# A change to a kernel

A Trainium2 kernel in raw Bass. Each change is traced through the code before it is run; then its result is given, and at the end why.

## The inputs

From the reference program:

~~~python
kernel_name = 'mk_vit_tower_cls_d1_tok_img768_r4_720362'
~~~

The reference program's inputs, by name, type and shape:

~~~text
x: float32 [16, 3, 96, 96]
cls_tok: float32 [1, 1, 192]
L0_tok_W_emb: float32 [768, 192]
L0_tok_b_emb: float32 [192]
L0_tok_pos_embedding: float32 [1, 37, 192]
L0_tok_cls_token: float32 [1, 1, 192]
L0_attn_qkv_w: float32 [576, 192]
L0_attn_out_w: float32 [192, 192]
L0_attn_anchor_q: float32 [1, 12, 192]
L0_attn_w_local: float32 []
L0_attn_w_stride: float32 []
L0_attn_w_global: float32 []
L0_ffn_Wg: float32 [192, 8]
L0_ffn_W1: float32 [8, 192, 768]
L0_ffn_b1: float32 [8, 768]
L0_ffn_W2: float32 [8, 768, 192]
L0_ffn_b2: float32 [8, 192]
~~~

## The kernel

This version passes the check below. Parts that the changes do not touch are left out, as marked.

~~~python
from contextlib import ExitStack
import numpy as np
# ... lines 3 to 9 stand in the diff
ACT = mybir.ActivationFunctionType
AX = mybir.AxisListType
IMAGES = 16
CH, SIDE, PATCH = 3, 96, 16
GRID = SIDE // PATCH
D = 192
SEQ = GRID * GRID + 2
TOK = IMAGES * SEQ
PER = 3
GTOK = PER * SEQ
GROUPS = -(-IMAGES // PER)
# ... lines 21 to 25 left out
TW = 2 * HD
# ... lines 27 to 30 left out
KCH = CH * PATCH * PATCH // 128
E, DF = 8, 768
FCH = DF // 128
TOP = 2
SLOTS = 128
REGION = -(-TOK // SLOTS)
EXTRA = (TOP * TOK - 1) // SLOTS
# ... lines 38 to 53 stand in the diff
ROWS = IMAGES * GRID
def group(g):
    n = min(PER, IMAGES - PER * g)
# ... lines 57 to 77 left out
_at = 0
# ... lines 79 to 85 stand in the diff
        p, n = CONSTS[name]
# ... lines 87 to 108 left out
    put("number", np.concatenate([np.arange(128)[:, None] + np.arange(GROUPS) * GTOK,
                                  np.arange(128)[:, None] + TOK], 1))
    put("repeat", np.arange(SEQ)[:, None] == (np.arange(GTOK) % SEQ)[None, :])
# ... lines 112 to 123 stand in the diff
                return stack.enter_context(nc.sbuf_tensor(name, shape, dt))
            return sb
        def sem(name):
            return ctx.enter_context(nc.semaphore(name))
# ... lines 128 to 134 stand in the diff
        rstd = sb("rstd", [GTOK, GROUPS])
        epsv = sb("epsv", [GTOK, 2])
        shift = sb("shift", [GTOK, GROUPS, 2])
        ones = sb("ones", [128, 256])
        lead = sb("lead", [1, 1])
        row = sb("row", [GTOK, GROUPS, TOP, ROW])
        blank = sb("blank", [SLOTS, ROW])
# ... lines 142 to 148 stand in the diff
        logit = sb("logit", [GTOK, GROUPS, E])
# ... lines 150 to 153 left out
        both = sb("both", [GTOK, GROUPS, E])
        run = sb("run", [GTOK, GROUPS + 1, E])
        pick = sb("pick", [GTOK, TOP, E])
# ... lines 157 to 168 stand in the diff
        aqT = sb("aqT", [HA, 2, HH, HD])
# ... lines 170 to 184 left out
        sb = pool(emb)
        ximg = sb("ximg", [ROWS, CH, PATCH, SIDE])
        xr = sb("xr", [ROWS, GRID, CH * PATCH, PATCH])
        qkvw = sb("qkvw", [HALF, 6, D])
# ... lines 189 to 195 stand in the diff
        qkexp = sb("qkexp", [GTOK, 2 * D])
# ... lines 197 to 210 left out
        w2_ahead.close()
# ... lines 212 to 218 stand in the diff
        full = sb("full", [1, E, REGION - 1])
        tiles = sb("tiles", [1, 4, E])
# ... lines 221 to 233 stand in the diff
        ident = const("ident")
        blk = const("blk")
# ... lines 236 to 241 left out
        before = const("before")
        ident_in = sem("ident_in")
        consts_in = sem("consts_in")
# ... lines 245 to 250 left out
        wv_in = sem("wv_in")
# ... lines 252 to 262 stand in the diff
        added = sem("added")
        xs_in = [sem(f"xs_in{i}") for i in range(NS)]
        out_done = sem("out_done")
# ... lines 266 to 285 left out
        pe_combine_turned = sem("pe_combine_turned")
# ... lines 287 to 293 stand in the diff
        dv_eps = sem("dv_eps")
        dv_posb_zero = sem("dv_posb_zero")
        dv_class_zero = sem("dv_class_zero")
# ... lines 297 to 315 left out
        dv_combine = sem("dv_combine")
# ... lines 317 to 326 stand in the diff
        ac_anchor_exp = sem("ac_anchor_exp")
# ... lines 328 to 344 left out
        ac_heads = sem("ac_heads")
# ... lines 346 to 370 stand in the diff
        def image_rows(c, wh):
# ... lines 372 to 375 left out
        def turned(u):
            return ps[u % 4][:, 0:3 * ROWS].rearrange("p (w i b) -> p w i b", w=3, b=IMAGES)
        def xhat_bank(g):
# ... lines 379 to 385 stand in the diff
            engine.wait_ge(pe_weights_turned, 6)
# ... lines 387 to 392 stand in the diff
        def _(sp):
            for c in range(CH):
                if c == CH - 1:
                    sp.dma_start(wemb[:], w_emb.rearrange("(k p) c -> p k c", p=128)).then_inc(wemb_in, 16)
# ... lines 397 to 403 stand in the diff
            sp.dma_start(posb[1:2, :], cls0.rearrange("a b d -> (a b) d")).then_inc(pos_in, 16)
            sp.dma_start(posb[2:SEQ, :], b_emb.partition_broadcast(SEQ - 2)).then_inc(pos_in, 16)
# ... lines 406 to 408 left out
            sp.dma_start(b2s[:], b2).then_inc(wg_in, 16)
# ... lines 410 to 441 stand in the diff
                    source = sent[j * REGION]
                else:
# ... lines 444 to 473 stand in the diff
                for _ in range(count):
                    pe.matmul(bank[:, 0:128], ones[:, 0:128], ones[:, 0:128], start=True, stop=True)
# ... lines 476 to 478 left out
            def turn_patches(k):
                for wh in range(2):
# ... lines 481 to 487 left out
                    for w in range(3):
                        last = pe.transpose(ps[u % 4][:, w * ROWS:(w + 1) * ROWS],
                                            xr[:, 3 * wh + w, 8 * k:8 * k + 8, :].rearrange("p y x -> p (y x)"),
                                            ident[0:ROWS, 0:ROWS])
# ... lines 492 to 498 stand in the diff
            def first_parts(k):
                if k == 0:
                    pe.wait_ge(wemb_in, 16)
                    pe.wait_ge(dv_class_zero, 1)
# ... lines 503 to 515 left out
            pe.wait_ge(consts_in, 16)
# ... lines 517 to 551 left out
            def xhat_turn(g):
                t0, n, _ = group(g)
# ... lines 554 to 567 left out
            def project_qkv(g):
                t0, n, _ = group(g)
# ... lines 570 to 588 left out
            def project_out(g):
                t0, n, _ = group(g)
# ... lines 591 to 595 left out
            def outputs(g, i):
                t0, n, imgs = group(g)
# ... lines 598 to 611 left out
                for kind in range(2):
                    for b in range(imgs):
                        cols = slice(b * SEQ, (b + 1) * SEQ)
                        for r in range(PAIRS):
                            rows = slice(TW * r, TW * (r + 1))
# ... lines 617 to 621 left out
            def key_sums(g):
                t0, n, _ = group(g)
# ... lines 624 to 632 left out
            def turn_keys(g):
                t0, n, imgs = group(g)
# ... lines 635 to 641 left out
            def turn_queries(g):
                t0, n, imgs = group(g)
# ... lines 644 to 659 left out
            def through_anchors(g):
                t0, n, imgs = group(g)
# ... lines 662 to 687 left out
            def scores(g, i):
                t0, n, _ = group(g)
# ... lines 690 to 700 left out
                for r in range(PAIRS):
                    rows = slice(TW * r, TW * (r + 1))
# ... lines 703 to 705 left out
            def from_anchors(g):
                t0, n, _ = group(g)
# ... lines 708 to 712 left out
            def x2_turn(g):
                t0, n, _ = group(g)
# ... lines 715 to 722 left out
            def logits(g):
                t0, n, _ = group(g)
# ... lines 725 to 729 left out
            def places(g):
                t0, n, _ = group(g)
# ... lines 732 to 747 left out
            def output_biases(gs):
# ... lines 749 to 754 left out
                for g in gs:
                    t0, n, _ = group(g)
                    pe.matmul(ps[(6, 7, 4)[g // 2]][0:n, (g % 2) * 256:(g % 2) * 256 + D], cT[:, t0:t0 + n], b2s[:],
                              start=True, stop=True).then_inc(pe_out_bias, 1)
            for t in range(GROUPS + 5):
# ... lines 760 to 812 left out
                if t == 0:
                    turn_anchors()
# ... lines 815 to 820 stand in the diff
            pe.matmul(ps[0][0:1, 0:E], ones[0:GTOK, 0:1], run[:, GROUPS, :], start=True, stop=True).then_inc(pe_counts, 1)
            output_biases(range(4))
# ... lines 823 to 907 stand in the diff
            def link(ins):
                links[0] += 1
                ins.then_inc(dv, 1)
# ... lines 911 to 917 stand in the diff
            ve.memset(wT[HALF:HALF + 1, 0, 0:2 * D], 1.0).then_inc(dv_row_ones, 1)
            ve.wait_ge(dv_class_zero, 1)
            def anchor_features():
# ... lines 921 to 923 left out
                ve.scalar_tensor_tensor(anc[3][:], anc[0][:], 0.0, anc[2][:], ALU.max, ALU.add).then_inc(dv_anchors, 1)
# ... lines 925 to 932 left out
            def blend_from_largest():
                ve.wait_ge(wv_in, 48)
                link(ve.tensor_reduce(wv[:, 3:4], wv[:, 0:3], AX.X, ALU.max))
                ve.tensor_scalar(wvn[:, 0:3], wv[:, 0:3], wv[:, 3:4], None, ALU.subtract).then_inc(dv_band_diff, 1)
# ... lines 937 to 960 left out
            def features(g):
                t0, n, _ = group(g)
# ... lines 963 to 968 left out
            def scaled_queries(g):
                t0, n, _ = group(g)
# ... lines 971 to 985 left out
            def over_anchors(g):
                t0, n, imgs = group(g)
# ... lines 988 to 1005 left out
            def windows(g, i):
                t0, n, _ = group(g)
# ... lines 1008 to 1012 left out
            def residual(g):
                t0, n, _ = group(g)
# ... lines 1015 to 1137 left out
# ... lines 1138 to 1157 stand in the diff
            link(ve.tensor_reduce(count, full[:], AX.X, ALU.add))
            link(ve.tensor_tensor(ge[:, 0, 0:E, :], count.unsqueeze(1).broadcast_to([1, E, E]),
# ... lines 1160 to 1166 left out
            link(ve.tensor_reduce(tabf[:], ge[:], AX.X, ALU.add))
            link(ve.tensor_tensor(tabf[:, 1, :], tabf[:, 1, :], number[:, :, 0], ALU.add))
# ... lines 1169 to 1201 stand in the diff
            for c in range(CH):
# ... lines 1203 to 1207 left out
            ac.wait_ge(dv_class_zero, 1)
            for c in range(CH):
                ac.wait_ge(x_in[c], 16 * GRID)
                ac.activation(patch_rows(c, 1), image_rows(c, 1), ACT.Copy).then_inc(ac_patch_rows, 1)
                for k in (2 * c, 2 * c + 1):
                    ac.wait_ge(pe_patch_turned, 2 * k + 2)
                    ac.activation(patches_of(1, k), turned(2 * k + 1), ACT.Copy).then_inc(ac_patches, 1)
# ... lines 1215 to 1218 left out
            ac.activation(hbase[:], ps[5][0:GTOK, 0:D], ACT.Copy).then_inc(ac_base, 1)
            ac.wait_ge(dv_eps, 2)
            def root(g, layer):
                t0, n, _ = group(g)
# ... lines 1223 to 1234 left out
            def xhat_out(g):
                t0, n, _ = group(g)
# ... lines 1237 to 1259 left out
            def heads_out(g):
                t0, n, _ = group(g)
# ... lines 1262 to 1266 left out
            def spread(g):
                t0, n, imgs = group(g)
                ac.wait_ge(pe_queries_turned, 2 * g + 1)
                if g >= 2:
                    ac.wait_ge(pe_scores, 2 * (g - 1))
                turned_q = ps[2][0:HALF, 0:2 * GTOK].rearrange("p (i t) -> p i t", i=2)[:, :, 0:n]
                for a in range(2):
                    ins = ac.activation(qlb[:, g % 2, :, a, 0:n], turned_q, ACT.Copy, scale=parity[:, a:a + 1])
                ins.then_inc(ac_local_queries, 1)
                if g >= 2:
                    ac.wait_ge(pe_heads, g - 1)
                ac.activation(qx[:, g % 2, 0, :, 0:n], halves_of(ps[2][0:HALF, 2 * GTOK:4 * GTOK], n), ACT.Copy).then_inc(ac_strided_queries, 1)
                ac.wait_ge(pe_queries_turned, 2 * g + 2)
                if g >= 2:
                    ac.wait_ge(pe_on_anchors, g - 1)
                ac.activation(qgT[:, g % 2, :, 0:n],
                              ps[1][0:HALF, 0:2 * GTOK].rearrange("p (i t) -> p i t", i=2)[:, :, 0:n], ACT.Copy).then_inc(ac_global_queries, 1)
            def weight(g):
                t0, n, _ = group(g)
                ac.wait_ge(dv_top, g + 1)
                ac.activation(share[0:n, g, 0:1], top[0:n, g, 0:1], ACT.Exp, bias=top[0:n, g, 1:2],
                              scale=-1.0).then_inc(ac_weight_exp, 1)
            def x2_out(g):
                t0, n, _ = group(g)
# ... lines 1291 to 1293 left out
                ac.activation(x2T[:, g % 2, :, 0:n],
                              ps[1][0:HALF, 0:2 * GTOK].rearrange("p (i t) -> p i t", i=2)[:, :, 0:n],
                              ACT.Copy).then_inc(ac_x2_turned, 1)
            patches_over(ac)
            def combine_out(c):
# ... lines 1299 to 1307 stand in the diff
                    ac.wait_ge(pe_keys_turned, t)
                    if t - 1 >= 3:
                        ac.wait_ge(pe_scores, 2 * (t - 3))
                    ac.activation(kT[:, (t - 1) % 3, :, 0:n + imgs],
                                  ps[3][0:HALF, 0:2 * (GTOK + PER)].rearrange("p (i t) -> p i t", i=2)[:, :, 0:n + imgs], ACT.Copy).then_inc(ac_keys_turned, 1)
# ... lines 1313 to 1320 left out
                if t == GROUPS + 3:
# ... lines 1322 to 1331 stand in the diff
                    weight(GROUPS - 1)
                if 0 <= t - 5 < GROUPS - 2:
                    x2_out(t - 5)
                if 0 <= t - 3 < GROUPS:
                    g = t - 3
                    t0, n, imgs = group(g)
# ... lines 1338 to 1340 left out
                    ac.activation(qx[:, g % 2, 1, :, 0:n], halves_of(ps[0][0:HALF, 0:2 * GTOK], n), ACT.Copy).then_inc(ac_from_anchors, 1)
                if 0 <= t - 6 < GROUPS - 3:
                    weight(t - 6)
                if t < GROUPS:
                    t0, n, _ = group(t)
# ... lines 1346 to 1348 left out
                    ac.activation(qkexp[0:n, :], ps[2][0:n, 0:2 * D], ACT.Exp, bias=epsv[0:n, 1:2]).then_inc(ac_exp, 1)
# ... lines 1350 to 1352 left out
                    ac.activation(vtok[0:n, t % 3, :], ps[3][0:n, 0:D], ACT.Copy).then_inc(ac_v, 1)
# ... lines 1354 to 1358 left out
                if t + 3 < GROUPS:
# ... lines 1360 to 1401 stand in the diff
            for k, w in enumerate((w_loc, w_str, w_glo)):
                po.dma_start(wv[:, k:k + 1], w.partition_broadcast(GTOK)).then_inc(wv_in, 16)
            for i in range(2):
                po.dma_start(anc[0][:, i, :], anchor_q.rearrange("o a (b d) -> (o a b) d", d=HD)[i * HA:(i + 1) * HA, :]).then_inc(anc_in, 16)
            def link(ins, signal=gp):
                linked[id(signal)] = linked.get(id(signal), 0) + 1
                ins.then_inc(signal, 1)
                po.wait_ge(signal, linked[id(signal)])
            po.wait_ge(dv_anchors, 2)
            po.wait_ge(consts_in, 16)
            for i in range(2):
                link(po.tensor_tensor(aqT[:, i], anc[3][:, i, :].unsqueeze(1).broadcast_to([HA, HH, HD]),
                                      ablk.rearrange("p (a d) -> p a d", d=HD), ALU.mult), gp_anchors)
# ... lines 1415 to 1430 stand in the diff
                link(po.tensor_copy(row[0:n, g, :, D:WIDE], row[0:n, g, 0, HEAD:D].unsqueeze(1).broadcast_to([n, TOP, TAIL])))
                link(po.tensor_copy(row[0:n, g, 1, 0:D], row[0:n, g, 0, 0:D]), gp_row)
            def scatter(g):
                n = group(g)[1]
                po.wait_ge(dv_row, g + 1)
# ... lines 1436 to 1440 left out
            for g in range(GROUPS):
                t0, n, imgs = group(g)
                if g >= 4:
                    copy_row(g - 4)
                po.wait_ge(ac_v, g + 1)
                if g >= 2:
                    po.wait_ge(pe_keys_values, g - 1)
# ... lines 1448 to 1456 left out
                if g >= 2:
                    po.wait_ge(pe_heads, g - 1)
# ... lines 1459 to 1462 left out
            po.wait_ge(sent_blank, 16)
# ... lines 1464 to 1470 left out
            copy_row(5)
# ... lines 1472 to 1484 stand in the diff
def kernel(**inputs):
# ... lines 1486 to 1499 left out
~~~

## The check

Each version is built for the chip and then run in the instruction-level simulator with its race detector on. The run must end, and the outputs must be finite and agree with the reference within bounds. A version can fail by a data race, a semaphore race, a deadlock, NaN or inf, wrong values, a read of memory that it has not written, or a refusal by the build. The simulator fills memory that was never written with NaN and refuses most reads of bytes that still belong to an earlier tile.

## Change 1, to the kernel above

~~~diff
--- before.py
+++ after.py
@@ -3,7 +3,6 @@
 import concourse.bass as bass
 from concourse import mybir
 F32 = mybir.dt.float32
-F32R = mybir.dt.float32r
 I32 = mybir.dt.int32
 U32 = mybir.dt.uint32
 ALU = mybir.AluOpType
@@ -38,16 +37,16 @@
 TILES = E + EXTRA
 EMPTY = E * REGION
 PASS = DF // 2
-AHEAD = 4
+FH = FCH // 2
 WARM = 30
 HEAD = 128
 TAIL = D - HEAD
 WIDE = D + TAIL
 ROW = WIDE + 2
 DIRECT = GROUPS - 3
-REPEATS = ((0, 1, 2), (3, 4, 5), (6, 7))
-BIAS_LO = 96
-END = BIAS_LO + 1
+SPREAD = 2
+NY = 4
+BLOCKS = -(-TOK // 128)
 NS = 6
 EPS_LN = 1e-5
 EPS_DEN = 1e-6
@@ -79,7 +78,8 @@
 for _n, (_p, _c) in CONSTS.items():
     OFF[_n] = _at
     _at += _c
-CONST_COLS = _at
+LOADED = _at
+CONST_COLS = _at + TOK
 def constants():
     c = np.zeros((128, CONST_COLS), np.float32)
     def put(name, a):
@@ -112,12 +112,12 @@
     put("expert", e)
     put("full", e[:, None] * REGION * SLOTS + np.arange(1, REGION)[None, :] * SLOTS)
     put("tile", np.broadcast_to(np.arange(EXTRA)[:, None], (EXTRA, E)))
+    c[:, LOADED:] = np.arange(TOK)
     return c
 def build(nc, x, cls_tok, w_emb, b_emb, pos_emb, cls0, qkv_w, out_w, anchor_q, w_loc, w_str, w_glo,
           wg, w1, b1, w2, b2, consts, out):
     sent = nc.dram_tensor("sent", (EMPTY + 1, SLOTS, ROW), F32).ap()
     sums = nc.dram_tensor("sums", (TOK + SLOTS, D), F32).ap()
-    halves = nc.dram_tensor("halves", (2, E, DF), F32).ap()
     with ExitStack() as ctx:
         def pool(stack):
             def sb(name, shape, dt=F32):
@@ -128,7 +128,7 @@
         psum = ctx.enter_context(nc.psum_tensor("ps", [128, 8, 512], F32))
         ps = [psum[:, i, :] for i in range(8)]
         sb = pool(ctx)
-        cst = sb("cst", [128, CONST_COLS])
+        cst = sb("cst", [128, LOADED])
         h = sb("h", [GTOK, GROUPS, D])
         stats = sb("stats", [GTOK, GROUPS, 6])
         mv = sb("mv", [GTOK, GROUPS, 2])
@@ -142,7 +142,6 @@
         wgs = sb("wgs", [HALF, 2, E])
         b2s = sb("b2s", [E, D])
         x2T = sb("x2T", [HALF, 2, 2, GTOK])
-        own = sb("own", [1, E], I32)
         woT = sb("woT", [HALF, 2, D])
         oT = sb("oT", [HALF, 2, 2, GTOK])
         comb = sb("comb", [GTOK, GROUPS, E])
@@ -157,12 +156,12 @@
         index = sb("index", [GTOK, GROUPS, TOP], U32)
         share = sb("share", [GTOK, GROUPS, 2])
         part = sb("part", [GTOK, E])
-        w1s = sb("w1s", [128, E, 2, DF])
+        w1h = sb("w1h", [128, E, DF])
+        w1t = sb("w1t", [2 * TAIL, E, PASS])
         b1s = sb("b1s", [E, DF])
-        b1hi = sb("b1hi", [E, DF], F32R)
-        b1lo = sb("b1lo", [E, DF], F32R)
+        b1T = sb("b1T", [128, E, FCH])
         w2_ahead = ctx.enter_context(ExitStack())
-        pool(w2_ahead)("w2_ahead", [128, AHEAD, FCH, D])
+        pool(w2_ahead)("w2_ahead", [128, E, FCH, D])
         attn = ExitStack()
         sb = pool(attn)
         wT = sb("wT", [HALF + 1, 2, 3 * D])
@@ -189,7 +188,7 @@
         outw = sb("outw", [HALF, 2, D])
         posa = sb("posa", [SEQ, D])
         posb = sb("posb", [SEQ, D])
-        xT = sb("xT", [128, KCH, TOK])
+        xP = sb("xP", [128, KCH, TOK])
         wemb = sb("wemb", [128, KCH, D])
         emb.close()
         sb = pool(attn)
@@ -212,7 +211,6 @@
         moe = ctx.enter_context(ExitStack())
         sb = pool(moe)
         w2s = sb("w2s", [128, E, FCH, D])
-        w1hi = sb("w1hi", [128, E, 2, DF], F32R)
         cT = sb("cT", [E, TOK])
         first = sb("first", [GTOK, GROUPS, D])
         counts = sb("counts", [1, E])
@@ -221,13 +219,18 @@
         ge = sb("ge", [1, 2, EXTRA, E])
         tabf = sb("tabf", [1, 2, EXTRA])
         tab = sb("tab", [1, 2, EXTRA], I32)
+        b1x = sb("b1x", [128, EXTRA, FCH])
+        w1hx = sb("w1hx", [128, 2, DF])
+        w1tx = sb("w1tx", [2 * TAIL, 2, PASS])
+        token = sb("token", [128, TOK])
+        which = sb("which", [SLOTS, SPREAD])
+        hot = sb("hot", [SLOTS, SPREAD, TOK])
+        before_last = sb("before_last", [128, BLOCKS, D])
+        final = sb("final", [128, BLOCKS, D])
         xs = sb("xs", [SLOTS, NS, ROW])
-        xhi = sb("xhi", [128, 2, 2, SLOTS], F32R)
-        xlo = sb("xlo", [128, 2, SLOTS], F32R)
-        xend = sb("xend", [END, 2, SLOTS], F32R)
-        hid = sb("hid", [SLOTS, DF])
-        hidT = sb("hidT", [128, FCH, SLOTS])
-        ys = sb("ys", [SLOTS, 2, D])
+        xT = sb("xT", [128, 2, 2, SLOTS])
+        hidT = sb("hidT", [128, 2, FCH, SLOTS])
+        ys = sb("ys", [SLOTS, NY, D])
         def const(name):
             p, n = CONSTS[name]
             return cst[:p, OFF[name]:OFF[name] + n]
@@ -252,11 +255,9 @@
         wg_in = sem("wg_in")
         w1_in = sem("w1_in")
         b1_in = sem("b1_in")
-        bias_out = sem("bias_out")
-        bias_in = sem("bias_in")
-        dup_in = [sem(f"dup_in{i}") for i in range(len(REPEATS))]
         w2_in = sem("w2_in")
-        w2_late = sem("w2_late")
+        token_in = sem("token_in")
+        last_in = sem("last_in")
         sent_blank = sem("sent_blank")
         sent_in = sem("sent_in")
         sums_in = sem("sums_in")
@@ -287,7 +288,8 @@
         pe_out_bias = sem("pe_out_bias")
         pe_tile_turned = sem("pe_tile_turned")
         pe_hidden = sem("pe_hidden")
-        pe_hidden_turned = sem("pe_hidden_turned")
+        pe_bias_turned = sem("pe_bias_turned")
+        pe_spread = sem("pe_spread")
         pe_answers = sem("pe_answers")
         dv = sem("dv")
         dv_row_ones = sem("dv_row_ones")
@@ -317,10 +319,12 @@
         dv_count = sem("dv_count")
         dv_tab = sem("dv_tab")
         dv_first = sem("dv_first")
-        dv_w1_low = sem("dv_w1_low")
-        dv_x_low = sem("dv_x_low")
+        dv_bias_turned = sem("dv_bias_turned")
+        dv_extra = sem("dv_extra")
+        dv_hot = sem("dv_hot")
+        dv_final = sem("dv_final")
+        dv_tokens = sem("dv_tokens")
         dv_hidden = sem("dv_hidden")
-        dv_hidden_turned = sem("dv_hidden_turned")
         ac_patch_rows = sem("ac_patch_rows")
         ac_patches = sem("ac_patches")
         ac_band_exp = sem("ac_band_exp")
@@ -346,25 +350,21 @@
         ac_x2_turned = sem("ac_x2_turned")
         ac_weight_exp = sem("ac_weight_exp")
         ac_combine_turned = sem("ac_combine_turned")
-        ac_w1_high = sem("ac_w1_high")
-        ac_x_high = sem("ac_x_high")
+        ac_tokens = sem("ac_tokens")
         ac_hidden = sem("ac_hidden")
-        ac_hidden_turned = sem("ac_hidden_turned")
         ac_answers = sem("ac_answers")
         gp = sem("gp")
         gp_anchors = sem("gp_anchors")
         gp_ktok_one = sem("gp_ktok_one")
         gp_blank = sem("gp_blank")
-        gp_own = sem("gp_own")
         gp_route_zero = sem("gp_route_zero")
-        gp_bias_split = sem("gp_bias_split")
         gp_vexp_zero = sem("gp_vexp_zero")
         gp_masked_values = sem("gp_masked_values")
         gp_head_values = sem("gp_head_values")
         gp_row = sem("gp_row")
         block = ctx.enter_context(nc.Block())
         def patches_of(wh, k):
-            return xT[:, k, :].rearrange("p (b s) -> p b s", s=SEQ)[:, :, 2:SEQ].rearrange(
+            return xP[:, k, :].rearrange("p (b s) -> p b s", s=SEQ)[:, :, 2:SEQ].rearrange(
                 "p b (i w) -> p w i b", w=GRID)[:, 3 * wh:3 * wh + 3]
         def patch_rows(c, wh):
             return xr[:, 3 * wh:3 * wh + 3, c * PATCH:(c + 1) * PATCH, :]
@@ -379,7 +379,6 @@
             return ps[7] if g >= 4 else ps[g % 2]
         def halves_of(bank, n):
             return bank.rearrange("p (i t) -> p i t", i=2)[:, :, 0:n]
-        w1lo = w1s[:].bitcast(F32R)
         def patches_over(engine):
             engine.wait_ge(pe_patch_turned, 2 * KCH)
         def turning_over(engine):
@@ -387,6 +386,16 @@
             engine.wait_ge(pe_base, 1)
         def embedding_over(engine):
             engine.wait_ge(pe_embedded, GROUPS)
+        def store_block(engine, b):
+            n = min(128, TOK - 128 * b)
+            flat = out.rearrange("b s d -> (b s) d")
+            engine.wait_ge(dv_final, b + 1)
+            engine.dma_start(flat[128 * b:128 * b + n, :], final[0:n, b, :]).then_inc(out_done, 16)
+        def tokens_copied(engine, j):
+            if j == 1:
+                engine.wait_ge(ac_tokens, 1)
+            else:
+                engine.wait_ge(dv_tokens, max(j, 1))
         def attention_over(engine):
             engine.wait_ge(pe_heads, GROUPS)
         @block.sync
@@ -397,7 +406,7 @@
                 for i in range(GRID):
                     if i % 3 < 2:
                         load_rows(sp, c, i)
-            sp.dma_start(cst[:, 128:], consts[:, 128:]).then_inc(consts_in, 16)
+            sp.dma_start(cst[:, 128:], consts[:, 128:LOADED]).then_inc(consts_in, 16)
             sp.wait_ge(dv_posb_zero, 1)
             sp.dma_start(posa[0:1, :], cls_tok.rearrange("a b d -> (a b) d")).then_inc(pos_in, 16)
             sp.dma_start(posa[1:SEQ, :], pos_emb[0]).then_inc(pos_in, 16)
@@ -410,32 +419,19 @@
             sp.wait_ge(x_in[CH - 1], 16 * GRID)
             sp.wait_ge(wemb_in, 16)
             sp.dma_start(b1s[:], b1).then_inc(b1_in, 16)
-            sp.dma_start(w1s[TAIL:END, :, 1, :], b1.partition_broadcast(END - TAIL)).then_inc(b1_in, 16)
             for e in range(0, E, 2):
-                sp.dma_start(w1s[:, e:e + 2, 0], w1[e:e + 2, 0:HEAD].rearrange("e p f -> p e f")).then_inc(w1_in, 16)
-                sp.dma_start(w1s[0:TAIL, e:e + 2, 1], w1[e:e + 2, HEAD:D].rearrange("e p f -> p e f")).then_inc(w1_in, 16)
+                sp.dma_start(w1h[:, e:e + 2], w1[e:e + 2, 0:HEAD].rearrange("e p f -> p e f")).then_inc(w1_in, 16)
+                for r in range(2):
+                    sp.dma_start(w1t[TAIL * r:TAIL * (r + 1), e:e + 2],
+                                 w1[e:e + 2, HEAD:D, PASS * r:PASS * (r + 1)].rearrange("e p f -> p e f")).then_inc(w1_in, 16)
             sp.wait_ge(gp_blank, 1)
             sp.dma_start(sent.rearrange("r p c -> p r c"),
                          blank[:].unsqueeze(1).broadcast_to([SLOTS, EMPTY + 1, ROW])).then_inc(sent_blank, 16)
             sp.dma_start(sums[TOK:], blank[:, 0:D]).then_inc(sums_in, 16)
-            def load_w2(e):
-                sp.dma_start(w2s[:, e], w2[e].rearrange("(k p) c -> p k c", p=128)).then_inc(w2_in if e < AHEAD else w2_late, 16)
-            for e in range(AHEAD):
-                load_w2(e)
-            sp.wait_ge(gp_bias_split, 2)
-            sp.wait_ge(b1_in, 32)
-            sp.dma_start(halves[0], b1hi[:].bitcast(F32)).then_inc(bias_out, 16)
-            sp.dma_start(halves[1], b1lo[:].bitcast(F32)).then_inc(bias_out, 16)
-            sp.wait_ge(bias_out, 32)
-            sp.dma_start(w1s[TAIL:TAIL + 1, :, 1, :], halves[0:1]).then_inc(bias_in, 16)
-            sp.dma_start(w1s[BIAS_LO:END, :, 1, :], halves[1:2]).then_inc(bias_in, 16)
+            for e in range(E):
+                sp.dma_start(w2s[:, e], w2[e].rearrange("(k p) c -> p k c", p=128)).then_inc(w2_in, 16)
             attention_over(sp)
-            def repeat_high(e):
-                sp.wait_ge(ac_w1_high, e + 1)
-                batch = [e in b for b in REPEATS].index(True)
-                sp.dma_start(w1hi[TAIL:128, e, 1, :].bitcast(F32), w1hi[0:TAIL, e, 1, :].bitcast(F32)).then_inc(dup_in[batch], 16)
-            for e in REPEATS[0]:
-                repeat_high(e)
+            sp.dma_start(token[:], consts[:, LOADED:]).then_inc(token_in, 16)
             sp.wait_ge(sent_in, 16 * TOP * GROUPS)
             def load_tile(j):
                 if j < E:
@@ -444,30 +440,24 @@
                     place_of = sp.value_load(tab[0:1, 1, j - E:j - E + 1], min_val=0, max_val=EMPTY)
                     source = sent[bass.ds(place_of, 1)].rearrange("r p c -> (r p) c")
                 sp.dma_start(xs[:, j % NS, :], source).then_inc(xs_in[j % NS], 16)
-            for j in range(3):
+            for j in range(NS):
                 load_tile(j)
-            for e in REPEATS[1]:
-                repeat_high(e)
-            for j in range(3, NS):
-                load_tile(j)
-            for e in range(AHEAD, E):
-                load_w2(e)
             for g in range(GROUPS):
                 t0, n, _ = group(g)
                 sp.wait_ge(dv_first, g + 1)
                 sp.dma_start(sums[t0:t0 + n, :], first[0:n, g, :]).then_inc(sums_in, 16)
-            for e in REPEATS[2]:
-                repeat_high(e)
             sp.wait_ge(dv_tab, 1)
             for j in range(NS, TILES):
                 sp.wait_ge(pe_tile_turned, j - NS + 1)
                 sp.wait_ge(added, 16 * (j - NS + 1))
                 load_tile(j)
-            sp.wait_ge(added, 16 * TILES)
-            flat = out.rearrange("b s d -> (b s) d")
-            sp.dma_start(flat.rearrange("(q r) c -> q (r c)", q=IMAGES),
-                         sums[0:TOK].rearrange("(q r) c -> q (r c)", q=IMAGES)).then_inc(out_done, 16)
-            sp.wait_ge(out_done, 16)
+            sp.wait_ge(added, 16 * (TILES - SPREAD))
+            sp.dma_start(before_last[:, 0:BLOCKS - 1],
+                         sums[0:128 * (BLOCKS - 1)].rearrange("(b p) c -> p b c", p=128)).then_inc(last_in, 16)
+            sp.dma_start(before_last[0:TOK - 128 * (BLOCKS - 1), BLOCKS - 1], sums[128 * (BLOCKS - 1):TOK]).then_inc(last_in, 16)
+            for b in range(0, BLOCKS, 2):
+                store_block(sp, b)
+            sp.wait_ge(out_done, 16 * BLOCKS)
         @block.tensor
         def _(pe):
             def hold_clock(bank, count):
@@ -492,7 +482,7 @@
                     last.then_inc(pe_patch_turned, 1)
             def embed_part(g, k):
                 t0, n, _ = group(g)
-                ins = pe.matmul(ps[6 + g % 2][0:n, 0:D], xT[:, k, t0:t0 + n], wemb[:, k, :],
+                ins = pe.matmul(ps[6 + g % 2][0:n, 0:D], xP[:, k, t0:t0 + n], wemb[:, k, :],
                                 start=(k == 0), stop=(k == KCH - 1))
                 if k == KCH - 1:
                     ins.then_inc(pe_embedded, 1)
@@ -815,6 +805,12 @@
                     xhat_turn(1)
                     embed(2)
                     embed(3)
+            def turn_biases():
+                pe.wait_ge(b1_in, 16)
+                pe.wait_ge(ac_combine_turned, 2)
+                for k in range(FCH):
+                    last = pe.transpose(ps[5][:, k * E:(k + 1) * E], b1s[:, k * 128:(k + 1) * 128], ident[0:E, 0:E])
+                last.then_inc(pe_bias_turned, 1)
             hold_clock(ps[3], 2)
             places(GROUPS - 1)
             pe.wait_ge(dv_both, 2 * GROUPS)
@@ -823,85 +819,76 @@
             turn_combine(range(4, GROUPS))
             hold_clock(ps[3], 3)
             output_biases(range(4, GROUPS))
+            turn_biases()
             hold_clock(ps[3], 2)
             def turn_tokens(j):
                 pe.wait_ge(xs_in[j % NS], 16 * (j // NS + 1))
                 if j >= 2:
-                    pe.wait_ge(dv_x_low, j - 1)
+                    tokens_copied(pe, j - 2)
                 pe.transpose(ps[j % 2][:, 0:SLOTS], xs[:, j % NS, 0:HEAD], ident)
                 pe.transpose(ps[j % 2][:, SLOTS:2 * SLOTS],
                              xs[:, j % NS, HEAD:WIDE],
                              ident).then_inc(pe_tile_turned, 1)
-            def of_expert(weights, expert):
-                return weights[:, bass.ds(expert, 1)].rearrange("p e f -> p (e f)")
-            def hidden(j, expert):
-                pe.wait_ge(ac_x_high, j + 1)
-                pe.wait_ge(dv_x_low, j + 1)
-                for c in range(2):
-                    if j >= 1:
-                        pe.wait_ge(dv_hidden if c else ac_hidden, j)
-                    cols = slice(c * PASS, (c + 1) * PASS)
-                    products = ((xhi[:, j % 2, 0, :], w1hi[:, :, 0, cols]),
-                                (xlo[:, j % 2, :], w1hi[:, :, 0, cols]),
-                                (xhi[:, j % 2, 0, :], w1lo[:, :, 0, cols]),
-                                (xhi[:, j % 2, 1, :], w1hi[:, :, 1, cols]),
-                                (xend[:, j % 2, :], w1lo[0:END, :, 1, cols]))
-                    for n, (xx, ww) in enumerate(products):
-                        last = pe.matmul(ps[2 + c][:, 0:PASS], xx, of_expert(ww, expert),
-                                         start=(n == 0), stop=(n == len(products) - 1))
-                    last.then_inc(pe_hidden, 1)
-            def turn_hidden(j):
+            def hidden(j):
+                tokens_copied(pe, j)
                 if j >= 1:
-                    pe.wait_ge(ac_hidden_turned, j)
-                    pe.wait_ge(dv_hidden_turned, j)
-                for c in range(2):
-                    pe.wait_ge(dv_hidden if c else ac_hidden, j + 1)
-                    for k in range(3):
-                        last = pe.transpose(ps[4 + c][:, k * 128:(k + 1) * 128],
-                                            hid[:, (3 * c + k) * 128:(3 * c + k + 1) * 128], ident)
-                    last.then_inc(pe_hidden_turned, 1)
-            def answers(j, expert):
+                    pe.wait_ge(ac_hidden, j)
+                    pe.wait_ge(dv_hidden, j)
+                if j >= E:
+                    pe.wait_ge(dv_extra, j - E + 1)
+                for q in range(FH):
+                    for r in range(2):
+                        k = FH * r + q
+                        heads = w1h[:, j, :] if j < E else w1hx[:, j % 2, :]
+                        pe.matmul(ps[2 + r][:, q * SLOTS:(q + 1) * SLOTS], heads[:, k * 128:(k + 1) * 128], xT[:, j % 2, 0, :], start=True, stop=False)
+                    for r in range(2):
+                        rows = slice(TAIL * r, TAIL * (r + 1))
+                        ends = w1t[rows, j, :] if j < E else w1tx[rows, j % 2, :]
+                        last = pe.matmul(ps[2 + r][:, q * SLOTS:(q + 1) * SLOTS], ends[:, q * 128:(q + 1) * 128],
+                                         xT[rows, j % 2, 1, :], start=False, stop=True)
+                last.then_inc(pe_hidden, 1)
+            def answers(j):
                 if j >= 2:
                     pe.wait_ge(ac_answers, j - 1)
-                pe.wait_ge(ac_hidden_turned, j + 1)
-                pe.wait_ge(dv_hidden_turned, j + 1)
+                pe.wait_ge(ac_hidden, j + 1)
+                pe.wait_ge(dv_hidden, j + 1)
+                if j == E:
+                    pe.wait_ge(dv_tab, 1)
+                if j >= E:
+                    expert = pe.value_load(tab[0:1, 0, j - E:j - E + 1], min_val=0, max_val=E - 1)
                 for k in range(FCH):
-                    last = pe.matmul(ps[6 + j % 2][:, 0:D], hidT[:, k, :],
-                                     of_expert(w2s[:, :, k, :], expert),
-                                     start=(k == 0), stop=(k == FCH - 1))
+                    if j < E:
+                        ww = w2s[:, j, k, :]
+                    else:
+                        ww = w2s[:, bass.ds(expert, 1), k, :].rearrange("p e f -> p (e f)")
+                    last = pe.matmul(ps[6 + j % 2][:, 0:D], hidT[:, j % 2, k, :], ww, start=(k == 0), stop=(k == FCH - 1))
                 last.then_inc(pe_answers, 1)
+            def spread(j):
+                s = j - (TILES - SPREAD)
+                pe.wait_ge(ac_answers, j + 1)
+                pe.wait_ge(dv_hot, s + 1)
+                for b in range(BLOCKS):
+                    n = min(128, TOK - 128 * b)
+                    ins = pe.matmul(ps[b][0:n, 0:D], hot[:, s, 128 * b:128 * b + n],
+                                    ys[:, j % NY, :], start=(s == 0), stop=(s == SPREAD - 1))
+                    if s == SPREAD - 1:
+                        ins.then_inc(pe_spread, 1)
             pe.wait_ge(dv_count, 1)
             turn_tokens(0)
             turn_tokens(1)
-            pe.wait_ge(gp_own, 1)
-            pe.wait_ge(bias_in, 32)
-            experts = {}
-            for j in range(TILES + 1):
-                if j < E:
-                    pe.wait_ge(ac_w1_high, j + 1)
-                    pe.wait_ge(dv_w1_low, j + 1)
-                    for batch, repeated in enumerate(REPEATS):
-                        if j == repeated[0]:
-                            pe.wait_ge(dup_in[batch], 16 * len(repeated))
-                    experts[j] = pe.value_load(own[0:1, j:j + 1], min_val=0, max_val=E - 1)
-                elif j < TILES:
-                    if j == E:
-                        pe.wait_ge(dv_tab, 1)
-                    experts[j] = pe.value_load(tab[0:1, 0, j - E:j - E + 1], min_val=0, max_val=E - 1)
-                if j < TILES:
-                    hidden(j, experts[j])
+            pe.wait_ge(w1_in, 16 * 3 * (E // 2))
+            for j in range(TILES):
+                hidden(j)
                 if j == 1:
-                    pe.wait_ge(w2_in, 16 * AHEAD)
-                if j == AHEAD + 1:
-                    pe.wait_ge(w2_late, 16 * (E - AHEAD))
+                    pe.wait_ge(w2_in, 16 * E)
+                    pe.wait_ge(dv_first, GROUPS - 2)
                 if j >= 1:
-                    answers(j - 1, experts[j - 1])
+                    answers(j - 1)
                 if j + 2 < TILES:
                     turn_tokens(j + 2)
-                if j == 0:
-                    pe.wait_ge(dv_first, GROUPS)
-                if j < TILES:
-                    turn_hidden(j)
+            answers(TILES - 1)
+            for j in range(TILES - SPREAD, TILES):
+                spread(j)
         @block.vector
         def _(ve):
             links = [0]
@@ -911,7 +898,7 @@
                 ve.wait_ge(dv, links[0])
             ve.memset(ones[:], 1.0).then_inc(dv_one, 1)
             ve.memset(posb[0:1, :], 0.0).then_inc(dv_posb_zero, 1)
-            ve.memset(xT[:].rearrange("p k (b s) -> p k b s", s=SEQ)[:, :, :, 0:2], 0.0).then_inc(dv_class_zero, 1)
+            ve.memset(xP[:].rearrange("p k (b s) -> p k b s", s=SEQ)[:, :, :, 0:2], 0.0).then_inc(dv_class_zero, 1)
             ve.memset(epsv[:, 0:1], EPS_LN).then_inc(dv_eps, 1)
             ve.memset(epsv[:, 1:2], -1.0).then_inc(dv_eps, 1)
             ve.memset(xhT[HALF:HALF + 1, 0, :], 1.0).then_inc(dv_row_ones, 1)
@@ -1138,20 +1125,9 @@
             send_direct(GROUPS - 1)
             combine(GROUPS - 1)
             attention_over(ve)
-            link(ve.tensor_scalar(xend[TAIL:BIAS_LO], ones[TAIL:BIAS_LO, 0:2].unsqueeze(2).broadcast_to([BIAS_LO - TAIL, 2, SLOTS]),
-                                  0.0, None, ALU.mult))
-            for r in (TAIL, BIAS_LO):
-                link(ve.tensor_copy(xend[r:r + 1], ones[r:r + 1, 0:2].unsqueeze(2).broadcast_to([1, 2, SLOTS])))
-            def weights_low(e):
-                ve.wait_ge(ac_w1_high, e + 1)
-                ve.tensor_tensor(w1lo[:, e, 0], w1s[:, e, 0], w1hi[:, e, 0].bitcast(F32), ALU.subtract)
-                ve.tensor_tensor(w1lo[0:TAIL, e, 1], w1s[0:TAIL, e, 1], w1hi[0:TAIL, e, 1].bitcast(F32),
-                                 ALU.subtract).then_inc(dv_w1_low, 1)
             ve.wait_ge(pe_counts, 1)
             ve.tensor_copy(counts[:], ps[0][0:1, 0:E]).then_inc(dv_count, 1)
             ve.wait_ge(dv_count, 1)
-            weights_low(0)
-            weights_low(1)
             count, start, end, rest = (tiles[:, k, :] for k in range(4))
             link(ve.tensor_tensor(full[:], counts[:].unsqueeze(2).broadcast_to([1, E, REGION - 1]),
                                   const("full").rearrange("p (e r) -> p e r", e=E), ALU.is_gt))
@@ -1169,33 +1145,50 @@
             link(ve.tensor_scalar(tabf[:, 0, :], tabf[:, 0, :], float(E - 1), None, ALU.min))
             link(ve.tensor_scalar(tabf[:, 1, :], tabf[:, 1, :], 1.0, float(EMPTY), ALU.add, ALU.min))
             ve.tensor_copy(tab[:], tabf[:]).then_inc(dv_tab, 1)
-            def tokens_low(j):
-                ve.wait_ge(ac_x_high, j + 1)
+            ve.wait_ge(pe_bias_turned, 1)
+            ve.tensor_copy(b1T[:].rearrange("p e k -> p k e"), ps[5][:, 0:FCH * E].rearrange("p (k e) -> p k e", e=E)).then_inc(dv_bias_turned, 1)
+            def tokens(j):
+                ve.wait_ge(pe_tile_turned, j + 1)
                 if j >= 2:
-                    ve.wait_ge(pe_hidden, 2 * (j - 1))
-                ve.tensor_tensor(xlo[:, j % 2, :], ps[j % 2][:, 0:SLOTS], xhi[:, j % 2, 0].bitcast(F32), ALU.subtract)
-                ve.tensor_tensor(xhi[TAIL:128, j % 2, 1, :], ps[j % 2][TAIL:128, SLOTS:2 * SLOTS],
-                                 xhi[TAIL:128, j % 2, 1].bitcast(F32), ALU.subtract).then_inc(dv_x_low, 1)
-            tokens_low(0)
-            tokens_low(1)
+                    ve.wait_ge(pe_hidden, j - 1)
+                ve.tensor_copy(xT[:, j % 2].rearrange("p i t -> p (i t)"), ps[j % 2][:, 0:2 * SLOTS]).then_inc(dv_tokens, 1)
+            def extra(j):
+                expert = ve.value_load(tab[0:1, 0, j - E:j - E + 1], min_val=0, max_val=E - 1)
+                ve.tensor_copy(b1x[:, j - E, :], b1T[:, bass.ds(expert, 1), :].rearrange("p e k -> p (e k)"))
+                ve.tensor_copy(w1hx[:, j % 2, :], w1h[:, bass.ds(expert, 1), :].rearrange("p e f -> p (e f)"))
+                ve.tensor_copy(w1tx[:, j % 2, :], w1t[:, bass.ds(expert, 1), :].rearrange("p e f -> p (e f)")).then_inc(dv_extra, 1)
+            def one_hot(j):
+                s = j - (TILES - SPREAD)
+                ve.wait_ge(pe_tile_turned, j + 1)
+                link(ve.tensor_copy(which[:, s:s + 1], xs[:, j % NS, WIDE + 1:].bitcast(U32)))
+                ve.tensor_scalar(hot[:, s, :], token[:], which[:, s:s + 1], None, ALU.is_equal).then_inc(dv_hot, 1)
+            tokens(0)
             for g in range(GROUPS):
                 t0, n, _ = group(g)
                 ve.wait_ge(pe_out_bias, 2 * (g // 2) + 2)
                 ve.tensor_tensor(first[0:n, g, :], ps[(6, 7, 4)[g // 2]][0:n, (g % 2) * 256:(g % 2) * 256 + D],
                                  h[0:n, g, :], ALU.add).then_inc(dv_first, 1)
             for j in range(TILES):
-                ve.wait_ge(pe_hidden, 2 * j + 2)
-                if j >= 1:
-                    ve.wait_ge(pe_hidden_turned, 2 * j)
-                ve.tensor_scalar(hid[:, PASS:DF], ps[3][:, 0:PASS], 0.0, None, ALU.max).then_inc(dv_hidden, 1)
+                ve.wait_ge(pe_hidden, j + 1)
+                if j >= 2:
+                    ve.wait_ge(pe_answers, j - 1)
+                for q in range(FH):
+                    k = FH + q
+                    bias = b1T[:, j, k:k + 1] if j < E else b1x[:, j - E, k:k + 1]
+                    last = ve.tensor_scalar(hidT[:, j % 2, k, :], ps[3][:, q * SLOTS:(q + 1) * SLOTS], bias, 0.0, ALU.add, ALU.max)
+                last.then_inc(dv_hidden, 1)
                 if j + 2 < TILES:
-                    tokens_low(j + 2)
-                ve.wait_ge(pe_hidden_turned, 2 * j + 2)
-                if j >= 1:
-                    ve.wait_ge(pe_answers, j)
-                ve.tensor_copy(hidT[:, 3:6, :].rearrange("p k t -> p (k t)"), ps[5][:, 0:PASS]).then_inc(dv_hidden_turned, 1)
-                if j + 2 < E:
-                    weights_low(j + 2)
+                    tokens(j + 2)
+                if E <= j + 2 < TILES:
+                    extra(j + 2)
+                if TILES - SPREAD <= j + 1 < TILES:
+                    one_hot(j + 1)
+            ve.wait_ge(last_in, 32)
+            for b in range(BLOCKS):
+                n = min(128, TOK - 128 * b)
+                ve.wait_ge(pe_spread, b + 1)
+                ve.tensor_tensor(final[0:n, b, :], ps[b][0:n, 0:D],
+                                 before_last[0:n, b, :], ALU.add).then_inc(dv_final, 1)
         @block.scalar
         def _(ac):
             ac.dma_start(cst[:, 0:128], consts[:, 0:128]).then_inc(ident_in, 16)
@@ -1299,9 +1292,6 @@
                 lo, hi = 4 * c * GTOK, (4 * GTOK, TOK)[c]
                 ac.wait_ge(pe_combine_turned, c + 1)
                 ac.activation(cT[:, lo:hi], ps[5][0:E, 0:hi - lo], ACT.Copy).then_inc(ac_combine_turned, 1)
-            def weights_high(e):
-                ac.activation(w1hi[:, e, 0], w1s[:, e, 0], ACT.Copy)
-                ac.activation(w1hi[0:TAIL, e, 1], w1s[0:TAIL, e, 1], ACT.Copy).then_inc(ac_w1_high, 1)
             for t in range(GROUPS + 5):
                 if 0 <= t - 1 < GROUPS:
                     t0, n, imgs = group(t - 1)
@@ -1322,10 +1312,7 @@
                     weight(GROUPS - 3)
                     x2_out(GROUPS - 2)
                 if t == GROUPS + 3:
-                    attention_over(ac)
-                    ac.wait_ge(w1_in, 16 * E)
                     root(GROUPS - 1, 1)
-                    weights_high(0)
                     weight(GROUPS - 2)
                     combine_out(0)
                     x2_out(GROUPS - 1)
@@ -1360,42 +1347,32 @@
                     root(t + 3, 0)
                 if 0 <= t - 4 < GROUPS - 1:
                     root(t - 4, 1)
-                if t >= GROUPS + 3:
-                    weights_high(t - GROUPS - 2)
-            weights_high(3)
-            weights_high(4)
-            def tokens_high(j):
-                ac.wait_ge(pe_tile_turned, j + 1)
-                if j >= 2:
-                    ac.wait_ge(pe_hidden, 2 * (j - 1))
-                ac.activation(xhi[:, j % 2], ps[j % 2][:, 0:2 * SLOTS].rearrange("p (i t) -> p i t", i=2), ACT.Copy)
-                ac.activation(xend[0:TAIL, j % 2, :], ps[j % 2][0:TAIL, SLOTS:2 * SLOTS], ACT.Copy).then_inc(ac_x_high, 1)
+            attention_over(ac)
             def weigh(j):
                 ac.wait_ge(pe_answers, j + 1)
+                if j >= NY:
+                    ac.wait_ge(added, 16 * (j - NY + 1))
+                ac.activation(ys[:, j % NY, :], ps[6 + j % 2][:, 0:D], ACT.Copy,
+                              scale=xs[:, j % NS, WIDE:WIDE + 1]).then_inc(ac_answers, 1)
+            combine_out(1)
+            ac.wait_ge(pe_tile_turned, 2)
+            ac.activation(xT[:, 1].rearrange("p i t -> p (i t)"), ps[1][:, 0:2 * SLOTS], ACT.Copy).then_inc(ac_tokens, 1)
+            ac.wait_ge(dv_bias_turned, 1)
+            for j in range(TILES):
+                if j >= E:
+                    ac.wait_ge(dv_extra, j - E + 1)
+                ac.wait_ge(pe_hidden, j + 1)
                 if j >= 2:
-                    ac.wait_ge(added, 16 * (j - 1))
-                ac.activation(ys[:, j % 2, :], ps[6 + j % 2][:, 0:D], ACT.Copy,
-                              scale=xs[:, j % NS, WIDE:WIDE + 1]).then_inc(ac_answers, 1)
-            weights_high(5)
-            combine_out(1)
-            tokens_high(0)
-            tokens_high(1)
-            for j in range(TILES):
-                ac.wait_ge(pe_hidden, 2 * j + 1)
-                if j >= 1:
-                    ac.wait_ge(pe_hidden_turned, 2 * j - 1)
-                ac.activation(hid[:, 0:PASS], ps[2][:, 0:PASS], ACT.Relu).then_inc(ac_hidden, 1)
+                    ac.wait_ge(pe_answers, j - 1)
+                for k in range(FH):
+                    bias = b1T[:, j, k:k + 1] if j < E else b1x[:, j - E, k:k + 1]
+                    last = ac.activation(hidT[:, j % 2, k, :], ps[2][:, k * SLOTS:(k + 1) * SLOTS], ACT.Relu, bias=bias)
+                last.then_inc(ac_hidden, 1)
                 if j >= 1:
                     weigh(j - 1)
-                if j + 2 < TILES:
-                    tokens_high(j + 2)
-                if j + 6 < E:
-                    weights_high(j + 6)
-                ac.wait_ge(pe_hidden_turned, 2 * j + 1)
-                if j >= 1:
-                    ac.wait_ge(pe_answers, j)
-                ac.activation(hidT[:, 0:3, :].rearrange("p k t -> p (k t)"), ps[4][:, 0:PASS], ACT.Copy).then_inc(ac_hidden_turned, 1)
             weigh(TILES - 1)
+            for b in range(1, BLOCKS, 2):
+                store_block(ac, b)
         @block.gpsimd
         def _(po):
             linked = {}
@@ -1415,16 +1392,12 @@
             link(po.memset(qktok[96:GTOK + 1], 1.0), gp_ktok_one)
             link(po.memset(blank[:, 0:WIDE + 1], 0.0))
             link(po.tensor_copy(blank[:, WIDE + 1:ROW].bitcast(U32), const("number")[:, GROUPS:GROUPS + 1]), gp_blank)
-            link(po.tensor_copy(own[:], const("expert")), gp_own)
             for g in range(GROUPS):
                 link(po.tensor_copy(row[:, g, :, WIDE + 1].bitcast(U32),
                                     const("number")[0:GTOK, g:g + 1].broadcast_to([GTOK, TOP])))
             link(po.memset(both[:], 0.0), gp_route_zero)
             link(po.memset(run[:, 0, :], 0.0), gp_route_zero)
             link(po.tensor_copy(run[0:1, 0, :], const("region")), gp_route_zero)
-            po.wait_ge(b1_in, 32)
-            link(po.tensor_copy(b1hi[:], b1s[:]), gp_bias_split)
-            link(po.tensor_tensor(b1lo[:], b1s[:], b1hi[:].bitcast(F32), ALU.subtract), gp_bias_split)
             def copy_row(g):
                 n = group(g)[1]
                 po.wait_ge(ac_x2, g + 1)
@@ -1472,13 +1445,13 @@
             scatter(4)
             scatter(5)
             po.wait_ge(sums_in, 16 * (GROUPS + 1))
-            for j in range(TILES):
+            for j in range(TILES - SPREAD):
                 po.wait_ge(ac_answers, j + 1)
                 if j >= 1:
                     po.wait_ge(added, 16 * j)
                 po.indirect_dma_start(sums, bass.IndirectOffsetOnAxis(ap=xs[:, j % NS, WIDE + 1:].bitcast(U32), axis=0),
-                                      ys[:, j % 2, :], None, compute_op=ALU.add).then_inc(added, 16)
-            po.wait_ge(added, 16 * TILES)
+                                      ys[:, j % NY, :], None, compute_op=ALU.add).then_inc(added, 16)
+            po.wait_ge(added, 16 * (TILES - SPREAD))
 _INS = ["x", "cls_tok", "L0_tok_W_emb", "L0_tok_b_emb", "L0_tok_pos_embedding", "L0_tok_cls_token",
         "L0_attn_qkv_w", "L0_attn_out_w", "L0_attn_anchor_q", "L0_attn_w_local", "L0_attn_w_stride",
         "L0_attn_w_global", "L0_ffn_Wg", "L0_ffn_W1", "L0_ffn_b1", "L0_ffn_W2", "L0_ffn_b2"]
~~~

### Trace

1. The hunks in order.
 - Constants: F32R and AHEAD go. FH=3, SPREAD=2, NY=4 and BLOCKS=5 arrive. The consts array gains TOK=608 columns after LOADED.
 - SBUF buffers removed: `own`, `b1hi`, `b1lo`, `w1s`, `w1hi`, `xhi`, `xlo`, `xend`, `hid`.
 - Buffers added: `w1h`, `w1t`, `b1T`, `b1x`, `w1hx`, `w1tx`, `token`, `which`, `hot`, `before_last`, `final`, and a new `xT`. The old `xT` becomes `xP`; `hidT`, `ys` and `w2_ahead` grow.
 - Semaphores: the bias, dup and split ones go. `token_in`, `last_in`, `pe_bias_turned`, `pe_spread`, `dv_extra`, `dv_hot`, `dv_final`, `dv_tokens`, `dv_bias_turned` and `ac_tokens` come.
 - SP: new w1 and w2 loads, a token load, `before_last` and the block stores.
 - PE: `turn_biases`, transposed `hidden`, `answers`, `spread` on banks 0 to 4.
 - DVE: `tokens`, `extra`, `one_hot`, final sums. ACT: half the hidden units, `weigh`, odd stores. GpSimd: adds for 15 tiles instead of 17.

2. Space. At the attention stage `w1s` loses 49152 bytes against 24576+12288; `b1hi` and `b1lo` lose 6144 and `own` 32. `b1T` adds 192 and `w2_ahead` 18432. The net is +160 bytes. In the last stage `w1hi` frees 49152, more than the additions. Growth is small.

3. Does loading all of `w2s` before `attention_over(sp)` hit attention data? `w2_ahead` is now `[128, E, FCH, D]`, exactly the shape of `w2s`, so `w2s` lies inside the reserved 36864 bytes. The PE waits `w2_in` at 16*8. This closes.

4. `combine_out(0)` now precedes `attention_over(ac)`. `cT` starts right after `w2s`, over the first attention buffer `wT` (2432 of 4608 bytes). ACT waits `pe_combine_turned` 1, which follows the qkv projections on the PE, where the Trainium skill's TensorE page says matmuls complete in program order. `root(GROUPS - 1, 1)` also stands before it, though its waits are left out. No fault shows.

5. w1: three DMAs per pair of experts over four pairs give 192, and PE waits `16 * 3 * (E // 2)` = 192. In `hidden`, q=0, r=1 has k=3: heads use columns 384 to 511, and tails use `w1t` partitions 64 to 127, columns 0 to 127, which were loaded from 384 on. `xT[64:128, :, 1]` holds the tail because columns D:WIDE of each row repeat it. Each bank has one open accumulation group at a time, so a later `start=True` clears bits only of finished groups. The two tail row tiles go to different banks, 2 and 3.

6. Token copies: `dv_tokens` is 1 after tile 0, 2 after tile 2, 3 after tile 3, 16 after tile 16. `tokens_copied` asks `max(j, 1)`, with `ac_tokens` for tile 1. Counts agree. Slot reuse: `tokens(2)` waits `pe_hidden` 1, after `hidden(0)`. Fine.

7. Biases: `turn_biases` waits `ac_combine_turned` 2 before overwriting bank 5, and `b1_in` 16 has its single DMA. ACT waits `dv_bias_turned`. DVE's first use waits `pe_hidden` 1, which waits `dv_tokens` 1, a later instruction on the FIFO DVE. Closed.

8. Extra tiles: does DVE's `value_load` of `tab` come too early, with no DVE wait on `dv_tab`? `extra(8)` runs in trip j=6 after `pe_hidden` 7; `hidden(6)` needs tile 6, which SP loads only after `dv_tab`. The same `pe_hidden` wait covers `w1_in`. `w1hx` slot 0 is rewritten for tile 10 in trip 8 after `pe_hidden` 9. `answers(8)` waits `dv_tab` itself. All closed.

9. `ys`: tile 4 waits `added` 16, tile 16 waits 208 of a final 240. Tiles 15 and 16 use slots 3 and 0 and stay there for `spread`. `hidT` waits `pe_answers` j-1. `load_tile(16)` waits `added` 176, reachable. No cyclic wait appears.

10. Banks for `spread`: `dv_hot` 1 follows `tokens(16)`, so bank 0 is free; `answers(16)` waited `ac_hidden` and `dv_hidden` 17, freeing 2 and 3; `dv_first` has finished with bank 4 long before. `answers(0)` waits `dv_first` 4, which frees 6 and 7. `start` on tile 15 and accumulation on tile 16 are consistent. `last_in` 32 has two DMAs, and `out_done` 80 has five.

11. `one_hot`: who orders its inputs? It runs `ve.tensor_scalar(hot[:, s, :], token[:], which[:, s:s + 1], ...)`. `which` is closed by `link`, and `xs` by `pe_tile_turned`, since PE waited `xs_in`. `token` is written by `sp.dma_start(token[:], consts[:, LOADED:]).then_inc(token_in, 16)`. Which line waits `token_in`?
 - The name is new, so a wait could stand only in the diff. In the DVE hunks the waits are `dv` (in `link`), `pe_heads` (in `attention_over`), `pe_counts`, `dv_count`, `pe_bias_turned`, `pe_tile_turned`, `pe_hidden`, `pe_out_bias`, `pe_answers`, `last_in`, `pe_spread`. None is `token_in`.
 - PE, ACT, GpSimd and SP have none either.

12. Could another wait order it indirectly? SP issues the token DMA before `load_tile(0)`, and DVE depends on those tile loads. But the Trainium skill's DMA page says two DMAs through one queue or engine are not ordered in completion and names the completion semaphore as the available ordering. Strongly ordered increments cover only the rings that each DMA uses; they carry no dependency that the code declares. SP's own later waits (`sent_in`, `dv_first`, `dv_tab`, `pe_tile_turned`, `added`, `dv_final`, `out_done`) do not name `token_in`. The DVE read in trip j=14 comes long after issue, so values would likely be right, but no edge joins the write to the read.

13. Forecast: counts, banks, shapes and slots all close except one. The read of `token` by the first `one_hot`, tile 15 in trip 14, is unordered with the SP DMA that fills it on every schedule. A race detector should report the data race; the remaining doubt is whether it takes a queue's order as an order.

Verdict before the run: it fails with a data race (chance of passing: 9 in 100).

### Result

The version passed the check. It also gave the right result on a Trainium2 chip.

## Why change 1 passed

A near version failed with a data race:

~~~text
PsumBankConflict: PSUM bank conflict (core 0): DVE READ(ps) and the earlier PE WRITE(ps) both use PSUM bank 4, partitions 0-31, and nothing orders them: the earlier instruction is PE instruction #1058 and engine DVE is only synchronized with PE instructions through #1057.
Prior Instruction I-2208 :  PE Matmult out=[dt.float32@ps_set+2304:[[4096, 128], [1, 192]]] in=[dt.float32@ys_set:[[768, 128], [1, 192]], dt.float32@hot_set+736:[[1216, 128], [1, 128]]] start_tensor_calc=False stop_tensor_calc=True tile_size=(128, 128) tile_position=(0, 0)  update:S[pe_spread]++1
[cut]
~~~

From that version to this one:

~~~diff
--- before.py
+++ after.py
@@ -870,6 +870,6 @@
                 for b in range(BLOCKS):
                     n = min(128, TOK - 128 * b)
-                    ins = pe.matmul(ps[(4, 5, 1)[b // 2]][0:n, (b % 2) * 256:(b % 2) * 256 + D], hot[:, s, 128 * b:128 * b + n],
-                                    ys[:, j % NY, :], start=(s == 0 and b % 2 == 0), stop=(s == SPREAD - 1), skip_group_check=True)
+                    ins = pe.matmul(ps[b][0:n, 0:D], hot[:, s, 128 * b:128 * b + n],
+                                    ys[:, j % NY, :], start=(s == 0), stop=(s == SPREAD - 1))
                     if s == SPREAD - 1:
                         ins.then_inc(pe_spread, 1)
@@ -1188,5 +1188,5 @@
                 n = min(128, TOK - 128 * b)
                 ve.wait_ge(pe_spread, b + 1)
-                ve.tensor_tensor(final[0:n, b, :], ps[(4, 5, 1)[b // 2]][0:n, (b % 2) * 256:(b % 2) * 256 + D],
+                ve.tensor_tensor(final[0:n, b, :], ps[b][0:n, 0:D],
                                  before_last[0:n, b, :], ALU.add).then_inc(dv_final, 1)
         @block.scalar
~~~

The most fragile place is the overlap of the last accumulation with the final sums. In the second `spread`, PE signals `pe_spread` once per block and continues. DVE waits `ve.wait_ge(pe_spread, b + 1)` and reads at once, so it drains block 0 while PE may be writing block 1.

`ps[b][0:n, 0:D]` keeps this legal: each of the five blocks has its own bank, so the bank DVE reads has received its last write.

The near version put blocks 0 and 1 in bank 4, at columns 0 and 256. The message's write starts at element 2304 = 4*512 + 256, which is block 1, PE instruction #1058. DVE was synchronized only through #1057, likely block 0's matmul. The per-block wait covered block 0's data but not the other half of the bank. The deciding rule is in the message and in the Trainium skill's PSUM page: engines must be ordered by bank and quadrant, not by address.

`token` has no wait on `token_in`. SP issues its load before `load_tile(0)`; both span 128 partitions, hence all 16 DMA engines. The skill's DMA page says a semaphore increment lands after every earlier write from that engine, across its queues. PE's full `xs_in` wait, then `pe_tile_turned`, therefore covers `token`. That the checker credits this order is inferred from the pass.

The trace in hindsight. Step 12 went wrong. It wrote "Strongly ordered increments cover only the rings that each DMA uses" and took the missing `token_in` wait as a race. The DMA page states that order per SDMA engine and across queues. The step never counted engines: `token[:]` and `xs[:, j % NS, :]` both have 128 as their slowest dimension on both sides, so k is 16 for each. With `token` issued first on SP, sixteen increments on `xs_in` imply that all of it landed. The page's warning about unordered DMAs concerns one DMA reading another's bytes without a completion wait; here a later DMA's full count is awaited. Step 13's claim that the read "is unordered with the SP DMA that fills it on every schedule" falls with it.

Step 10 checked that the banks were free before `spread`, but did not examine DVE draining bank b while PE still writes later blocks. `ps[b]` with `pe_spread` at `b + 1` closes that.

To carry over. When a consumer drains PSUM block by block while PE goes on accumulating, check that no later block shares the bank. Before calling an unawaited load a race, check whether a later load issued on the same queue, with a full semaphore wait, uses all the DMA engines that the first one used.
